# A change to a kernel

A Trainium2 kernel in raw Bass. Each change is traced through the code before it is run; then its result is given, and at the end why.

## The inputs

The reference program's inputs, by name, type and shape:

~~~text
L0_attn_x: float32 [4, 1024, 512]
L0_attn_qkv_w: float32 [1536, 512]
L0_attn_qkv_norm_w: float32 [512]
L0_attn_proj_w: float32 [512, 512]
L0_attn_proj_norm_w: float32 [512]
L0_attn_norm_w: float32 [512]
L0_attn_s: float32 [16]
L0_ffn_w_gate: float32 [2048, 512]
L0_ffn_w_up: float32 [2048, 512]
L0_ffn_w_down: float32 [512, 2048]
~~~

## The kernel

This version passes the check below. Parts that the changes do not touch are left out, as marked.

~~~python
import numpy as np
import concourse.bass as bass
from concourse import mybir
F32, F16, U32, I32 = mybir.dt.float32, mybir.dt.float16, mybir.dt.uint32, mybir.dt.int32
ALU = mybir.AluOpType
ACT = mybir.ActivationFunctionType
AX = mybir.AxisListType
P = 128
D = 512
KT = D // P
HEADS, HD = 16, 32
HPG = P // HD
GROUPS = HEADS // HPG
BATCH, SEQ = 4, 1024
TOK = BATCH * SEQ
BLK = 512
TPB = BLK // P
BPB = SEQ // BLK
NBLK = TOK // BLK
HALF = 2 * P
HID = 2048
HT = HID // P
NQ = 4
HPQ = HT // NQ
STEPS = 2 * GROUPS
SMALL = 280
LN_EPS, RMS_EPS, OUT_EPS = 1e-5, float(np.finfo(np.float32).eps), 1e-6
MAGIC = 1.5 * 2.0 ** 23
LEAST = 1e-12
X_SCALE = 2.0 ** 10
H_SCALE = 2.0 ** 9
QKV_SCALE = 2.0 ** -4
SCORE_SCALE = 2.0 ** -20
QL_SCALE = 2.0 ** -24
OUT_UNIT = 2.0 ** 32
class Count:
    def __init__(self, nc, name, per, before=0):
        self.sem, self.per, self.before = nc.alloc_semaphore(name), per, before
    def at(self, blk, k):
        if isinstance(blk, int):
            return self.before + self.per * blk + k
        return blk * self.per + (self.before + k)
def schedule():
    tiles = [[(kind, h) for h in range(HPQ * q, HPQ * (q + 1)) for kind in ("G", "U")] for q in range(NQ)]
    down = [[("D", q, c) for c in range(TPB)] for q in range(NQ)]
    def mix(q):
        return [x for n in range(TPB) for x in (*tiles[q][2 * n:2 * n + 2], down[q - 1][n])]
    fill = iter(tiles[0] + mix(1) + mix(2) + tiles[3] + down[2] + down[3])
    def f(n=1):
        return [next(fill) for _ in range(n)]
    seq = [("V", 0), ("V", 1), ("Q", 0), ("K", 0)]
    for s in range(STEPS):
        after = s == GROUPS
        seq += f() + [("SC", s, 0), ("KT", s)]
        seq += [("NR", 0)] * after + f() + [("ZT", 0)] * after + f()
        seq += [("KV", s), ("O", s, 0)] + [("PJ", 0), ("ZT", 1)] * after + [("SC", s, 1)]
        if s + 1 < STEPS:
            seq += [("Q", s + 1), ("K", s + 1)]
        if s + 1 == STEPS:
            seq += [("ST", 0)]
        seq += f() + [("PJ", 1)] * after + f() + [("O", s, 1)]
        if s + 1 == GROUPS:
            seq += [("V", 2), ("NA", 0), ("V", 3), ("NA", 1)]
    seq += f() + [("TX", 0), ("TX", 1), ("NA", 2)] + f() + [("NA", 3)] + f() + [("TH", 0), ("TH", 1), ("NR", 1)]
    seq += f() + [("ZT", 2), ("ST", 1)] + f() + [("PJ", 2), ("ZT", 3), ("TX", 2), ("TX", 3)]
    seq += f() + [("PJ", 3)] + f() + [("TH", 2), ("TH", 3)] + f()
    assert not list(fill)
    return seq
def with_weights(seq):
    at = {n: [] for n in range(NQ * (2 * HPQ + TPB))}
    for piece, ns in PIECE_FILLS.items():
        at[ns[1]].append(("WB", piece))
        for kind, n in zip(("WA", "WH", "WC"), ns):
            for i in range(4):
                at[n + i // 2].append((kind, piece, i))
    quarters = lambda kind, n: [(kind, n, i) for i in range(4)]
    out, fills = [], 0
    for it in seq:
        out += {("V", 0): quarters("WA", 0) + quarters("WA", 1), ("V", 1): [("WN", 0)],
                ("Q", 0): [("WB", 0)] + quarters("WH", 0) + [("WB", 1)] + quarters("WC", 0) + [("WP", 0)],
                ("K", 0): quarters("WH", 1), ("G", 0): quarters("WC", 1)}.get(it, [])
        if it[0] in ("G", "U", "D"):
            out += sorted(at[fills], key=lambda x: x[1])
            fills += 1
        out.append(it)
    for q in range(NQ):
        for kind, it in (("gate", ("G", HPQ * q)), ("up", ("U", HPQ * q)), ("down", ("D", q, 0))):
            assert out.index(("WC", PIECES.index((kind, q)), 3)) < out.index(it), (kind, q)
    for n in range(2, len(PIECES)):
        assert out.index(("WC", n - 2, 3)) < out.index(("WA", n, 0)), n
    return out
SEQUENCE = schedule()
PIECES = [("gate", 0), ("up", 0), ("gate", 1), ("up", 1), ("down", 0), ("gate", 2), ("up", 2), ("down", 1),
          ("gate", 3), ("up", 3), ("down", 2), ("down", 3)]
PIECE_FILLS = {2: (1, 3, 3), 3: (3, 5, 6), 4: (6, 8, 9), 5: (8, 10, 11), 6: (13, 15, 16), 7: (16, 18, 19),
               8: (21, 23, 24), 9: (25, 27, 28), 10: (30, 32, 33), 11: (35, 37, 38)}
SEQUENCE_0 = with_weights(SEQUENCE)
FIRST_TILES = [("ST", 0), ("TX", 0), ("TX", 1), ("TH", 0), ("TH", 1),
               ("ST", 1), ("TX", 2), ("TX", 3), ("TH", 2), ("TH", 3)]
DVE_PIECES = 5
Y_ADDS = [it for it in SEQUENCE if it[0] in ("D", "PJ")]
POOLED = [it for it in SEQUENCE if it[0] in ("V", "Q", "K", "KT", "KV", "ZT", "PJ", "TX", "TH", "D")]
N_SHARED = 4
assert len(POOLED) % N_SHARED == 0
def build(nc, x, qkv_t, proj_t, gate_t, up_t, down_t, qn_w, on_w, pn_w, s_row, s_part, out, spill):
    def sb(name, shape, dt):
        return nc.alloc_sbuf_tensor(name, shape, dt)
    wg = [sb(f"wg_{n}", [P, KT, HID], F16) for n in ("hi", "lo")]
    wu = [sb(f"wu_{n}", [P, KT, HID], F16) for n in ("hi", "lo")]
    wd = [sb(f"wd_{n}", [P, HT, D], F16) for n in ("hi", "lo")]
# ... lines 111 to 119 left out
    z = [arena[:, 7680 + 256 * n:7936 + 256 * n].bitcast(F16).rearrange("p (k t) -> p k t", k=KT)
         for n in range(2)]
    xt = [sb(f"xt_{n}", [P, KT, BLK], F16) for n in ("hi", "lo")]
    ht = [sb(f"ht_{n}", [P, KT, BLK], F16) for n in ("hi", "lo")]
    xin = sb("xin", [P, 2, D], F32)
    v = [sb(f"v_{n}", [P, 2, D], F16) for n in ("hi", "lo")]
    qb = [sb(f"qb_{n}", [P, 2, HPG, P], F16) for n in ("hi", "lo")]
    kf = [sb(f"kf_{n}", [P, HALF], F16) for n in ("hi", "lo")]
    ql = sb("ql", [P, 2, HALF], F32)
    kl = sb("kl", [P, HALF], F32)
    kt = [sb(f"kt_{n}", [P, HALF], F16) for n in ("hi", "lo")]
    kvm = kl[:, :].rearrange("p (c t) -> p c t", c=2)
    state = sb("state", [P, 2, GROUPS, P], F32)
    state1 = sb("state1", [P, P], F32)
    sm = sb("sm", [P, HPG, P], F32)
    smp = [sb(f"sm_{n}", [P, HPG, P], F16) for n in ("hi", "lo")]
    sg = sb("sg", [P, BLK], F32)
    ramp_diff, ramp, ramp_back = sm[:, 2, :], sm[:, 3, :], sg[:, 0:P]
    x_late = wd[0][:, 3 * HPQ:4 * HPQ, :].rearrange("p i n -> p (i n)").bitcast(F32).rearrange("p (c n) -> p c n", c=2)
    max_row = [x_late[:, n % 8 // 4, P * (n % 4):P * (n % 4 + 1)] for n in range(len(PIECES))]
# ... lines 140 to 148 left out
    def table(*shape):
        start = used[0]
        used[0] += int(np.prod(shape))
        assert used[0] <= SMALL
        flat = small[:, start:used[0]]
        return flat if len(shape) == 1 else flat.rearrange("p (a b) -> p a b", a=shape[0])
# ... lines 155 to 158 left out
    pm = table(16)
# ... lines 160 to 176 left out
    banks = [nc.alloc_psum_tensor(f"bank{n}", [P, 512], F32) for n in range(8)]
    b_gate, b_up, b_sc, b_o = banks[0], banks[1], banks[2], banks[3]
    shared = banks[4:8]
    def bank_of(it):
        return shared[POOLED.index(it) % N_SHARED]
    C = lambda name, per, before=0: Count(nc, name, per, before)
    pe = {k: C("pe_" + k, n, b) for k, n, b in (
        ("V", 4, 0), ("Q", 8, 0), ("K", 8, 0), ("KT", 8, 0), ("KV", 8, 0), ("SC", 16, 0), ("O", 16, 0),
        ("ZT", 4, 1), ("PJ", 4, 0), ("TX", 4, 4), ("TH", 4, 4), ("G", 16, 0), ("U", 16, 0), ("D", 16, 0))}
    ac = {k: C("act_" + k, n, b) for k, n, b in (
        ("V", 4, 0), ("Q", 8, 0), ("K", 8, 0), ("KT", 8, 0), ("SM", 16, 0), ("SQ", 4, 0), ("Z", 4, 0),
        ("TX", 4, 4), ("TH", 4, 4), ("SILU", 16, 1), ("GH", 16, 0))}
    ve = {k: C("dve_" + k, n, b) for k, n, b in (
        ("V", 4, 0), ("Q", 8, 1), ("K", 8, 1), ("KT", 8, 1), ("KVM", 8, 1), ("S1", 8, 0), ("S2", 8, 0),
        ("SM", 16, 1), ("SL", 16, 0), ("OUT", 8, 1), ("SUM", 4, 1), ("U", 2, 0), ("ZN", 4, 0), ("Z", 4, 1),
        ("Y", 20, 21), ("XN", 4, 4), ("H", 4, 4), ("TX", 4, 4), ("TH", 4, 4), ("VAR", 2, 2),
        ("GT", 16, 1), ("GL", 16, 1), ("CHAIN", 12, 12), ("KEEP", 1, 0))}
    po = {k: C("pool_" + k, n, b) for k, n, b in (("RS", 2, 2), ("R", 2, 0))}
    ld_x = [C(f"ld_x{n}", 32) for n in range(2)]
    ld_y, st_y = C("ld_y", 16), C("st_y", 64, 16)
    def sem(name):
        return nc.alloc_semaphore(name)
    ld_qn, ld_on, ld_first = sem("ld_qn"), sem("ld_on"), [sem(f"ld_first{c}") for c in range(TPB)]
    ld_tab, ld_proj = sem("ld_tab"), sem("ld_proj")
    ld_qkv = [sem(f"ld_qkv{n}") for n in range(KT)]
    ld_piece = [sem(f"ld_piece{n}") for n in range(2)]
    s_ident, s_pool, s_arg, s_exp, s_mask, s_tab = (sem(n) for n in (
        "ident", "pool_chain", "exponents", "exp", "masked", "tables"))
    s_pro, s_sum, s_tern, s_red, s_all, s_scale, s_whi, s_ones, s_abs, s_clip, s_spill = (sem(n) for n in (
        "pro_chain", "beta_sum", "ternary", "piece_max", "piece_allmax", "piece_scale", "piece_hi",
        "beta_total", "beta_part", "clipped", "max_spilled"))
    s_wlo = {"dve": sem("piece_lo_dve"), "pool": sem("piece_lo_pool")}
    dram = {"gate": gate_t, "up": up_t, "down": down_t}
    def slot(n):
        return stage[:, n % 2, :, :]
    def piece_parts(n):
        kind, q = PIECES[n]
        if kind == "down":
            return [w[:, HPQ * q:HPQ * (q + 1), :] for w in wd]
        return [w[:, :, 512 * q:512 * (q + 1)] for w in (wg if kind == "gate" else wu)]
    def cut(n):
        return (s_wlo["dve"], n + 1) if n < DVE_PIECES else (s_wlo["pool"], n + 1 - DVE_PIECES)
    def raw(c):
        if c < KT:
            return arena[:, 3 * D * c:3 * D * (c + 1)], wq[:, c, :]
        return arena[:, 6144:8192], wp[:, :, :].rearrange("p k n -> p (k n)")
    def x_tile(blk, c):
        return x_late[:, c % 2, :] if ahead(blk) and c >= 2 else xin[:, c % 2, :]
    def ahead(blk):
        return isinstance(blk, int) and blk < 0
    def shared_free(it, blk, executed):
        order = [i for i in POOLED if i in executed]
        n, at = order.index(it), bank_of(it)
# ... lines 230 to 240 left out
    def tensor_item(e, it, blk, executed):
        kind = it[0]
        if kind in ("V", "Q", "K", "KT", "KV", "ZT", "PJ", "TX", "TH", "D"):
# ... lines 244 to 246 left out
            bank = bank_of(it)
        def products(dst, lhs, rhs, start=True, stop=True):
            for n, (a, b) in enumerate(zip(lhs, rhs)):
                last = e.matmul(dst, a, b, start=start and n == 0, stop=stop and n == len(lhs) - 1)
            return last
        if kind == "V":
            c = it[1]
            e.wait_ge(ve["TH"].sem, ve["TH"].at(blk, c + 1 - 4))
            t = slice(P * c, P * (c + 1))
            products(bank[:, :], [ht[n][:, k, t] for k in range(KT) for n in range(2)],
                     [wq[:, k, 2 * D:3 * D] for k in range(KT) for n in range(2)]).then_inc(pe["V"].sem, 1)
        elif kind in ("Q", "K"):
            s = it[1]
            a, j = divmod(s, GROUPS)
            e.wait_ge(ve["TH"].sem, ve["TH"].at(blk, 2 * a + 2 - 4))
            f = (D if kind == "K" else 0) + P * j
            products(bank[:, 0:HALF], [wq[:, k, f:f + P] for k in range(KT) for n in range(2)],
                     [ht[n][:, k, HALF * a:HALF * (a + 1)] for k in range(KT) for n in range(2)])\
                .then_inc(pe[kind].sem, 1)
        elif kind == "KT":
            s = it[1]
            e.wait_ge(ve["K"].sem, ve["K"].at(blk, s + 1))
            for c in range(2):
                last = e.transpose(bank[:, P * c:P * (c + 1)], kl[:, P * c:P * (c + 1)], ident[:, :])
            last.then_inc(pe["KT"].sem, 1)
        elif kind == "SC":
            _, s, c = it
            e.wait_ge(ve["K"].sem, ve["K"].at(blk, s + 1))
            e.wait_ge(ve["SM"].sem, ve["SM"].at(blk, 2 * s + c))
            t = slice(P * c, P * (c + 1))
            products(b_sc[:, :], [kf[0][:, t], kf[0][:, t], kf[1][:, t]],
                     [qb[n][:, c, :, :] for n in (0, 1, 0)]).then_inc(pe["SC"].sem, 1)
        elif kind == "KV":
            s = it[1]
            j = s % GROUPS
            e.wait_ge(ve["KT"].sem, ve["KT"].at(blk, s + 1))
            e.wait_ge(ve["V"].sem, ve["V"].at(blk, 2 * (s // GROUPS) + 2))
            for c in range(2):
                t, f = slice(P * c, P * (c + 1)), slice(P * j, P * (j + 1))
                last = products(bank[:, t], [kt[0][:, t], kt[0][:, t], kt[1][:, t]],
                                [v[n][:, c, f] for n in (0, 1, 0)])
            last.then_inc(pe["KV"].sem, 1)
        elif kind == "O":
            _, s, c = it
# ... lines 291 to 299 left out
            for h in range(HPG):
                f = slice(P * j + HD * h, P * j + HD * (h + 1))
                last = products(b_o[:, P * c + HD * h:P * c + HD * (h + 1)],
                                [smp[0][:, h, :], smp[0][:, h, :], smp[1][:, h, :]],
                                [v[n][:, c, f] for n in (0, 1, 0)], start=False, stop=h == HPG - 1)
            last.then_inc(pe["O"].sem, 1)
        elif kind == "ZT":
            c = it[1]
            e.wait_ge(ve["ZN"].sem, ve["ZN"].at(blk, c + 1))
            for k in range(KT):
                last = e.transpose(bank[:, P * k:P * (k + 1)], o[:, c % 2, P * k:P * (k + 1)], ident[:, :])
            last.then_inc(pe["ZT"].sem, 1)
        elif kind == "PJ":
            c = it[1]
            if c == 0:
                e.wait_ge(s_tern, KT + 1)
            e.wait_ge(ve["Z"].sem, ve["Z"].at(blk, c + 1))
            products(bank[:, :], [z[n][:, k, :] for k in range(KT) for n in range(2)],
                     [wp[:, k, :] for k in range(KT) for n in range(2)]).then_inc(pe["PJ"].sem, 1)
        elif kind in ("TX", "TH"):
            c = it[1]
            made = ve["XN" if kind == "TX" else "H"]
            e.wait_ge(made.sem, made.at(blk, c + 1))
            for k in range(KT):
                last = e.transpose(bank[:, P * k:P * (k + 1)], x_tile(blk, c)[:, P * k:P * (k + 1)], ident[:, :])
            last.then_inc(pe[kind].sem, 1)
        elif kind in ("G", "U"):
            h = it[1]
            if (kind, h) == ("G", 0):
                e.wait_ge(ve["TX"].sem, ve["TX"].at(blk, 0))
            if h % HPQ == 0:
                e.wait_ge(*cut(PIECES.index(("gate" if kind == "G" else "up", h // HPQ))))
            t = slice(P * h, P * (h + 1))
            w, bank, free = (wg, b_gate, ac["SILU"]) if kind == "G" else (wu, b_up, ve["GT"])
            e.wait_ge(free.sem, free.at(blk, h))
            products(bank[:, :], [w[n][:, k, t] for k in range(KT) for n in (0, 0, 1)],
                     [xt[n][:, k, :] for k in range(KT) for n in (0, 1, 0)]).then_inc(pe[kind].sem, 1)
        elif kind == "D":
            _, q, c = it
            e.wait_ge(ve["GL"].sem, ve["GL"].at(blk, HPQ * (q + 1)))
            if c == 0:
                e.wait_ge(*cut(PIECES.index(("down", q))))
            g, t = gated[q % 2], slice(P * c, P * (c + 1))
            products(bank[:, :], [g[n][:, i, t] for i in range(HPQ) for n in (0, 0, 1)],
                     [wd[n][:, HPQ * q + i, :] for i in range(HPQ) for n in (0, 1, 0)]).then_inc(pe["D"].sem, 1)
    def scalar_item(e, it, blk):
        kind = it[0]
        if kind == "V":
            e.wait_ge(pe["V"].sem, pe["V"].at(blk, it[1] + 1))
            e.activation(v[0][:, it[1] % 2, :], bank_of(it)[:, :], ACT.Copy, scale=QKV_SCALE).then_inc(ac["V"].sem, 1)
        elif kind == "Q":
            e.wait_ge(pe["Q"].sem, pe["Q"].at(blk, it[1] + 1))
            for h in range(HPG):
                r = slice(HD * h, HD * (h + 1))
                last = e.activation(qb[0][r, :, h, :], bank_of(it)[r, 0:HALF].rearrange("p (c t) -> p c t", c=2),
                                    ACT.Copy, scale=QKV_SCALE)
            last.then_inc(ac["Q"].sem, 1)
        elif kind == "K":
            e.wait_ge(pe["K"].sem, pe["K"].at(blk, it[1] + 1))
            e.activation(kf[0][:, :], bank_of(it)[:, 0:HALF], ACT.Copy, scale=QKV_SCALE).then_inc(ac["K"].sem, 1)
        elif kind == "KT":
            e.wait_ge(pe["KT"].sem, pe["KT"].at(blk, it[1] + 1))
            e.activation(kt[0][:, :], bank_of(it)[:, 0:HALF], ACT.Copy).then_inc(ac["KT"].sem, 1)
        elif kind == "SC":
            _, s, c = it
            e.wait_ge(ve["SM"].sem, ve["SM"].at(blk, 2 * s + c + 1))
            e.activation(smp[0][:, :, :], sm[:, :, :], ACT.Copy).then_inc(ac["SM"].sem, 1)
        elif kind == "NA":
            c = it[1]
            e.wait_ge(ve["OUT"].sem, ve["OUT"].at(blk, 4 * (c // 2) + 4))
            e.wait_ge(ve["SUM"].sem, ve["SUM"].at(blk, c))
            e.activation(osq[:, :], o[:, c % 2, :], ACT.Square, accum_out=nrm[:, 0, c % 2:c % 2 + 1])\
                .then_inc(ac["SQ"].sem, 1)
        elif kind == "ZT":
            c = it[1]
            e.wait_ge(pe["ZT"].sem, pe["ZT"].at(blk, c + 1))
            e.activation(z[0][:, :, :], bank_of(it)[:, :].rearrange("p (k t) -> p k t", k=KT), ACT.Copy)\
                .then_inc(ac["Z"].sem, 1)
        elif kind in ("TX", "TH"):
            c = it[1]
            dst, scale = (xt, X_SCALE) if kind == "TX" else (ht, 1.0)
            e.wait_ge(pe[kind].sem, pe[kind].at(blk, c + 1))
            e.activation(dst[0][:, :, P * c:P * (c + 1)], bank_of(it)[:, :].rearrange("p (k t) -> p k t", k=KT),
                         ACT.Copy, scale=scale).then_inc(ac[kind].sem, 1)
        elif kind == "G":
            h = it[1]
            q = h // HPQ
            e.wait_ge(pe["G"].sem, pe["G"].at(blk, h + 1))
            e.wait_ge(ve["GL"].sem, ve["GL"].at(blk, h))
            e.activation(sg[:, :], b_gate[:, :], ACT.Silu, scale=sgate[:, q:q + 1]).then_inc(ac["SILU"].sem, 1)
        elif kind == "U":
            h = it[1]
            q = h // HPQ
            e.wait_ge(ve["GT"].sem, ve["GT"].at(blk, h + 1))
            e.activation(gated[q % 2][0][:, h % HPQ, :], sg[:, :], ACT.Copy).then_inc(ac["GH"].sem, 1)
    chain = [0]
    def vector_item(e, it, blk):
        kind = it[0]
        def lo(dst, src, scale, hi, ready, k):
            e.wait_ge(ready.sem, ready.at(blk, k))
            if scale == 1.0:
                return e.tensor_tensor(dst, src, hi, ALU.subtract)
            return e.scalar_tensor_tensor(out=dst, in0=src, scalar=scale, in1=hi, op0=ALU.mult, op1=ALU.subtract)
        def link(ins):
            chain[0] += 1
            ins.then_inc(ve["CHAIN"].sem, 1)
            e.wait_ge(ve["CHAIN"].sem, ve["CHAIN"].at(blk, chain[0]))
        if kind == "V":
            c = it[1] % 2
            lo(v[1][:, c, :], bank_of(it)[:, :], QKV_SCALE, v[0][:, c, :], ac["V"], it[1] + 1).then_inc(ve["V"].sem, 1)
        elif kind == "Q":
            s = it[1]
            b = bank_of(it)
            for h in range(HPG):
                r = slice(HD * h, HD * (h + 1))
                lo(qb[1][r, :, h, :], b[r, 0:HALF].rearrange("p (c t) -> p c t", c=2), QKV_SCALE,
                   qb[0][r, :, h, :], ac["Q"], s + 1)
            e.tensor_tensor(ql[:, s % 2, :].rearrange("p (c t) -> p c t", c=2),
                            b[:, 0:HALF].rearrange("p (c t) -> p c t", c=2),
                            lam_q[:, s % GROUPS, :].unsqueeze(1).to_broadcast([P, 2, P]), ALU.mult)\
                .then_inc(ve["Q"].sem, 1)
        elif kind == "K":
            s = it[1]
            b = bank_of(it)
            lo(kf[1][:, :], b[:, 0:HALF], QKV_SCALE, kf[0][:, :], ac["K"], s + 1)
            e.tensor_tensor(kl[:, :].rearrange("p (c t) -> p c t", c=2),
                            b[:, 0:HALF].rearrange("p (c t) -> p c t", c=2),
                            lam_k[:, s % GROUPS, :].unsqueeze(1).to_broadcast([P, 2, P]), ALU.mult)\
                .then_inc(ve["K"].sem, 1)
        elif kind == "KT":
            s = it[1]
            lo(kt[1][:, :], bank_of(it)[:, 0:HALF], 1.0, kt[0][:, :], ac["KT"], s + 1).then_inc(ve["KT"].sem, 1)
        elif kind == "SC":
            _, s, c = it
            j, k = s % GROUPS, 2 * s + c + 1
            e.wait_ge(pe["SC"].sem, pe["SC"].at(blk, k))
            e.tensor_tensor(sm[:, :, :], b_sc[:, :].rearrange("p (h t) -> p h t", h=HPG),
                            mask[:, HPG * j:HPG * (j + 1), :], ALU.mult).then_inc(ve["SM"].sem, 1)
            lo(smp[1][:, :, :], sm[:, :, :], 1.0, smp[0][:, :, :], ac["SM"], k).then_inc(ve["SL"].sem, 1)
        elif kind == "KV":
            s = it[1]
            a, j = divmod(s, GROUPS)
            e.wait_ge(pe["KV"].sem, pe["KV"].at(blk, s + 1))
            e.scalar_tensor_tensor(out=kvm, in0=bank_of(it)[:, 0:HALF].rearrange("p (c t) -> p c t", c=2),
                                   scalar=part[:, 5, j:j + 1], in1=diag[:, :].unsqueeze(1).to_broadcast([P, 2, P]),
# ... lines 445 to 451 left out
        elif kind == "O":
# ... lines 453 to 455 left out
            a, j = divmod(s, GROUPS)
            e.wait_ge(pe["O"].sem, pe["O"].at(blk, 2 * s + 2))
            e.wait_ge(pe["ZT"].sem, pe["ZT"].at(blk, 2 * a))
            e.tensor_tensor(o[:, :, P * j:P * (j + 1)].rearrange("p c (h d) -> p c h d", h=HPG),
                            b_o[:, 0:HALF].rearrange("p (c h d) -> p c h d", c=2, h=HPG),
                            head[:, 3, HPG * j:HPG * (j + 1)].unsqueeze(1).unsqueeze(3).to_broadcast([P, 2, HPG, HD]),
                            ALU.mult).then_inc(ve["OUT"].sem, 1)
        elif kind == "NA":
            c = it[1]
            e.wait_ge(ac["SQ"].sem, ac["SQ"].at(blk, c + 1))
            e.tensor_tensor_reduce(out=osq[:, :], in0=osq[:, :], in1=on2_b[:, :], scale=1.0, scalar=0.0,
                                   op0=ALU.mult, op1=ALU.add, accum_out=nrm[:, 1, c % 2:c % 2 + 1])\
# ... lines 468 to 478 left out
        elif kind == "ZT":
            c = it[1]
            lo(z[1][:, :, :], bank_of(it)[:, :].rearrange("p (k t) -> p k t", k=KT), 1.0, z[0][:, :, :],
               ac["Z"], c + 1).then_inc(ve["Z"].sem, 1)
        elif kind in ("PJ", "D"):
            c, k = it[-1], Y_ADDS.index(it)
# ... lines 485 to 488 left out
            e.wait_ge(ve["Y"].sem, ve["Y"].at(blk, k))
            e.scalar_tensor_tensor(out=y[:, c, :], in0=bank_of(it)[:, :],
                                   scalar=beta[:, 8:9] if kind == "PJ" else cd[:, it[1]:it[1] + 1],
                                   in1=y[:, c, :], op0=ALU.mult, op1=ALU.add).then_inc(ve["Y"].sem, 1)
# ... lines 493 to 521 left out
        elif kind == "TH":
            c = it[1]
            lo(ht[1][:, :, P * c:P * (c + 1)], bank_of(it)[:, :].rearrange("p (k t) -> p k t", k=KT), 1.0,
               ht[0][:, :, P * c:P * (c + 1)], ac["TH"], c + 1).then_inc(ve["TH"].sem, 1)
        elif kind == "U":
            h = it[1]
            q = h // HPQ
            e.wait_ge(pe["U"].sem, pe["U"].at(blk, h + 1))
            e.wait_ge(ac["SILU"].sem, ac["SILU"].at(blk, h + 1))
            e.scalar_tensor_tensor(out=sg[:, :], in0=b_up[:, :], scalar=cu[:, q:q + 1], in1=sg[:, :],
                                   op0=ALU.mult, op1=ALU.mult).then_inc(ve["GT"].sem, 1)
            lo(gated[q % 2][1][:, h % HPQ, :], sg[:, :], 1.0, gated[q % 2][0][:, h % HPQ, :], ac["GH"], h + 1)\
                .then_inc(ve["GL"].sem, 1)
    def pool_item(e, it, blk):
        if it[0] == "ST":
            e.wait_ge(ve["VAR"].sem, ve["VAR"].at(blk, it[1] + 1))
            e.tensor_tensor(rs[:, :, :], var_ab[:, 0:2, :], mhalf[:, :].rearrange("p (a b) -> p a b", a=2), ALU.pow)\
                .then_inc(po["RS"].sem, 1)
        elif it[0] == "NR":
            e.wait_ge(ve["U"].sem, ve["U"].at(blk, it[1] + 1))
            e.tensor_tensor(nrm[:, 4, :], nrm[:, 3, :], mhalf[:, 0:2], ALU.pow).then_inc(po["R"].sem, 1)
    def rows(start, n):
        return slice(start, start + n) if isinstance(start, int) else bass.ds(start, n)
    def load_x(e, blk, row, c):
        if ahead(blk):
            e.dma_start(x_tile(blk, c), x[rows(row + P * c, P), :]).then_inc(ld_first[c], 16)
            return
        e.wait_ge(pe["TH"].sem, pe["TH"].at(blk, c - 1))
        e.dma_start(xin[:, c % 2, :], x[rows(row + P * c, P), :]).then_inc(ld_x[c % 2].sem, 16)
    def blocks(e, body):
        body(0)
        with e.Fori(1, NBLK) as blk:
            body(blk)
    with nc.Block() as block:
        @block.sync
        def _(e):
            e.sem_inc(st_y.sem, st_y.before)
            for c in range(TPB):
                load_x(e, -1, 0, c)
            e.dma_start(qn_b[:, :], qn_w.partition_broadcast(P)).then_inc(ld_qn, 16)
            for c in range(KT):
                e.dma_start(raw(c)[0], qkv_t[:, 1536 * c:1536 * (c + 1)]).then_inc(ld_qkv[c], 16)
            def load_piece(n):
                kind, q = PIECES[n]
                if n >= 2:
                    e.wait_ge(*cut(n - 2))
                e.dma_start(slot(n), dram[kind][q, :, :, :]).then_inc(ld_piece[n % 2], 16)
            e.dma_start(raw(KT)[0], proj_t).then_inc(ld_proj, 16)
            def spread_max(n):
                e.wait_ge(s_red, n + 1)
                e.dma_start(spill[n, :], pm[:, n]).then_inc(s_spill, 16)
                e.wait_ge(s_spill, 16 * (n + 1))
                e.dma_start(max_row[n], spill[n, :].partition_broadcast(P)).then_inc(s_all, 16)
            for n in range(2):
                load_piece(n)
            e.dma_start(on2_b[:, :], on_w.partition_broadcast(P)).then_inc(ld_on, 16)
            e.dma_start(op_b[:, :], pn_w.partition_broadcast(P)).then_inc(ld_on, 16)
            def body(blk):
                if isinstance(blk, int):
                    e.wait_ge(s_tern, KT)
                e.wait_ge(st_y.sem, st_y.at(blk, 0))
                e.dma_start(y[:, :, :], x[rows(blk * BLK, BLK), :].rearrange("(c p) n -> p c n", p=P))\
                    .then_inc(ld_y.sem, 16)
                if isinstance(blk, int):
                    for n in range(len(PIECES)):
                        spread_max(n)
                        if n >= 1 and n + 1 < len(PIECES):
                            load_piece(n + 1)
                row = (blk + 1) % NBLK * BLK
                for c in range(TPB):
                    load_x(e, blk, row, c)
                for c in range(TPB):
                    k = max(n for n, it in enumerate(Y_ADDS) if it[-1] == c) + 1
                    e.wait_ge(ve["Y"].sem, ve["Y"].at(blk, k))
                    e.dma_start(out[rows(blk * BLK + P * c, P), :], y[:, c, :]).then_inc(st_y.sem, 16)
            blocks(e, body)
            e.wait_ge(st_y.sem, st_y.at(NBLK, 0))
        @block.gpsimd
        def _(e):
            done = [0]
            def link(ins):
                done[0] += 1
                ins.then_inc(s_pool, 1)
                e.wait_ge(s_pool, done[0])
# ... lines 606 to 625 left out
            for h in range(HEADS):
                last = e.tensor_scalar(mask[:, h, :], ramp_diff, head[:, 0, h:h + 1], head[:, 1, h:h + 1],
                                       ALU.mult, ALU.add)
                if h + 1 == HEADS // 2:
                    pool_item(e, FIRST_TILES[5], -1)
            last.then_inc(s_arg, 1)
            for n in range(2):
                e.memset(qb[n][:, :, :, :].bitcast(U32), 0)
            e.memset(state[:, 0, :, :], 0.0)
            for n in range(NBLK):
                bound = 0.0 if n % BPB == 0 else float(np.finfo(np.float32).max)
                e.memset(keep[:, 0, n:n + 1], -bound)
                e.memset(keep[:, 1, n:n + 1], bound)
            e.wait_ge(s_exp, 1)
            e.affine_select(out=mask[:, :, :], in_=mask[:, :, :], compare_op=ALU.is_ge, fill=0.0, base=0,
                            pattern=[[0, HEADS], [1, P]], channel_multiplier=-1).then_inc(s_mask, 1)
            def body(blk):
                for it in SEQUENCE_0 if isinstance(blk, int) else SEQUENCE:
                    if it[0] == "WP":
                        e.wait_ge(s_clip, KT)
                        w = raw(KT)[0]
                        link(e.tensor_scalar(w, w, beta[:, 5:6], MAGIC, ALU.mult, ALU.add))
                        e.tensor_scalar(w, w, MAGIC + 1.0, MAGIC - 1.0, ALU.min, ALU.max).then_inc(s_clip, 1)
                    elif it[0] == "WC" and it[1] >= DVE_PIECES:
                        _, n, i = it
                        e.wait_ge(s_whi, 4 * n + i + 1)
                        hi_part, lo_part = piece_parts(n)
                        last = e.tensor_tensor(lo_part[:, i, :], slot(n)[:, i, :], hi_part[:, i, :], ALU.subtract)
                        if i == 3:
                            last.then_inc(cut(n)[0], 1)
                    else:
                        pool_item(e, it, blk)
            blocks(e, body)
        @block.scalar
        def _(e):
# ... lines 661 to 663 left out
            def weight_sum(c):
                src, dst = raw(c)
                e.wait_ge(ld_qkv[c] if c < KT else ld_proj, 16)
                e.activation(dst, src, ACT.Abs, accum_out=beta[:, 12 + c:13 + c] if c < KT else beta[:, 1:2])\
                    .then_inc(s_abs, 1)
            def unmagic(c):
                src, dst = raw(c)
                e.wait_ge(s_clip, c + 1)
                e.activation(dst, src, ACT.Copy, bias=-MAGIC).then_inc(s_tern, 1)
            for it in FIRST_TILES[:3]:
                scalar_item(e, it, -1)
# ... lines 675 to 699 left out
            def body(blk):
                for it in SEQUENCE_0 if isinstance(blk, int) else SEQUENCE:
                    if it[0] == "WH":
                        _, n, i = it
                        e.wait_ge(s_scale, n + 1)
                        last = e.activation(piece_parts(n)[0][:, i, :], slot(n)[:, i, :], ACT.Copy, scale=ws[:, n:n + 1])
                        if n >= DVE_PIECES:
                            last = e.activation(slot(n)[:, i, :], slot(n)[:, i, :], ACT.Copy, scale=ws[:, n:n + 1])
                        last.then_inc(s_whi, 1)
                    elif it[0] == "WP":
                        unmagic(KT)
                    scalar_item(e, it, blk)
# ... lines 712 to 727 left out
        def _(e):
            done = [0]
            def link(ins):
                done[0] += 1
                ins.then_inc(s_pro, 1)
                e.wait_ge(s_pro, done[0])
# ... lines 734 to 741 left out
            def power(a, b):
                link(e.tensor_scalar(am[:, a:b], am[:, a:b], LEAST, None, ALU.max))
                link(e.tensor_scalar(p2[:, a:b].bitcast(U32), am[:, a:b].bitcast(U32), 0x7F800000, None, ALU.bitwise_and))
                link(e.reciprocal(ip[:, a:b], p2[:, a:b]))
# ... lines 746 to 752 left out
            link(e.tensor_reduce(beta[:, 15:16], raw(KT - 1)[0], axis=AX.X, op=ALU.add, apply_absolute_value=True))
            e.wait_ge(s_abs, KT - 1)
            e.tensor_reduce(beta[:, 0:1], beta[:, 12:16], axis=AX.X, op=ALU.add).then_inc(s_sum, 1)
            e.wait_ge(s_ones, 1)
            link(e.tensor_scalar(beta[:, 2:3], b_gate[:, 0:1], 1.0 / (3 * D * D), 1e-5, ALU.mult, ALU.max))
            link(e.reciprocal(beta[:, 4:5], beta[:, 2:3]))
            for c in range(KT):
                if c == KT - 1:
                    e.wait_ge(s_ones, 2)
                    link(e.tensor_scalar(beta[:, 3:4], b_up[:, 0:1], 1.0 / (D * D), 1e-5, ALU.mult, ALU.max))
                    link(e.reciprocal(beta[:, 5:6], beta[:, 3:4]))
                w = raw(c)[0]
                link(e.tensor_scalar(w, w, beta[:, 4:5], MAGIC, ALU.mult, ALU.add))
                e.tensor_scalar(w, w, MAGIC + 1.0, MAGIC - 1.0, ALU.min, ALU.max).then_inc(s_clip, 1)
            e.sem_inc(ve["CHAIN"].sem, ve["CHAIN"].before - chain[0])
            link(e.tensor_scalar(beta[:, 6:7], beta[:, 2:3], p2[:, 12:13], 1.0 / H_SCALE, ALU.mult, ALU.mult))
# ... lines 769 to 772 left out
            def weights(it):
# ... lines 774 to 783 left out
                elif it[0] == "WA":
                    i = it[2]
                    e.wait_ge(ld_piece[n % 2], 16 * (n // 2 + 1))
                    if n and i == 0:
                        e.wait_ge(s_red, n)
                    last = e.tensor_reduce(pm4[:, i:i + 1], slot(n)[:, i, :], axis=AX.X, op=ALU.max,
                                           apply_absolute_value=True)
                    if i == 3:
                        link(last)
                        e.tensor_reduce(pm[:, n:n + 1], pm4[:, :], axis=AX.X, op=ALU.max).then_inc(s_red, 1)
                elif it[0] == "WB":
                    e.wait_ge(s_all, 16 * (n + 1))
                    link(e.tensor_reduce(am[:, n:n + 1], max_row[n], axis=AX.X, op=ALU.max))
                    power(n, n + 1)
                    if kind == "gate":
                        e.tensor_scalar(sgate[:, q:q + 1], p2[:, n:n + 1], 2.0 ** -24, None, ALU.mult)
                        e.tensor_scalar(cu[:, q:q + 1], ip[:, n:n + 1], 2.0 ** -29, None, ALU.mult)
                    if kind == "down":
                        g, u = PIECES.index(("gate", q)), PIECES.index(("up", q))
                        link(e.tensor_scalar(cd[:, q:q + 1], p2[:, g:g + 1], p2[:, u:u + 1], None, ALU.mult))
                        e.tensor_scalar(cd[:, q:q + 1], cd[:, q:q + 1], p2[:, n:n + 1], 2.0 ** -9, ALU.mult, ALU.mult)
                    e.tensor_scalar(ws[:, n:n + 1], ip[:, n:n + 1], 2.0 ** 14, None, ALU.mult).then_inc(s_scale, 1)
                elif it[0] == "WC" and n < DVE_PIECES:
                    i = it[2]
                    e.wait_ge(s_whi, 4 * n + i + 1)
                    hi_part, lo_part = piece_parts(n)
                    last = e.scalar_tensor_tensor(out=lo_part[:, i, :], in0=slot(n)[:, i, :], scalar=ws[:, n:n + 1],
                                                  in1=hi_part[:, i, :], op0=ALU.mult, op1=ALU.subtract)
                    if i == 3:
                        last.then_inc(cut(n)[0], 1)
            def body(blk):
                chain[0] = 0
                if not isinstance(blk, int):
                    e.wait_ge(ve["S2"].sem, ve["S2"].at(blk, 0))
                    e.tensor_scalar(state[:, 0, :, :].rearrange("p j n -> p (j n)"),
                                    state[:, 0, :, :].rearrange("p j n -> p (j n)"),
                                    keep[:, 0, bass.ds(blk, 1)], keep[:, 1, bass.ds(blk, 1)], ALU.max, ALU.min)\
                        .then_inc(ve["KEEP"].sem, 1)
                    e.wait_ge(ve["KEEP"].sem, ve["KEEP"].at(blk, 0))
                for it in SEQUENCE_0 if isinstance(blk, int) else SEQUENCE:
                    if it[0][0] == "W":
# ... lines 825 to 829 left out
def kernel(L0_attn_x, L0_attn_qkv_w, L0_attn_qkv_norm_w, L0_attn_proj_w, L0_attn_proj_norm_w,
# ... lines 831 to 833 left out
    def a(t):
        return np.asarray(t)
# ... lines 836 to 849 left out
    aps = [nc.dram_tensor(n, t.shape, mybir.dt.from_np(t.dtype), kind="ExternalInput").ap() for n, t in arrays.items()]
    out = nc.dram_tensor("out", (TOK, D), F32, kind="ExternalOutput").ap()
    spill = nc.dram_tensor("spill", (len(PIECES), P), F32).ap()
# ... lines 853 to 856 left out
~~~

## The check

Each version is built for the chip and then run in the instruction-level simulator with its race detector on. The run must end, and the outputs must be finite and agree with the reference within bounds. A version can fail by a data race, a semaphore race, a deadlock, NaN or inf, wrong values, a read of memory that it has not written, or a refusal by the build. The simulator fills memory that was never written with NaN and refuses most reads of bytes that still belong to an earlier tile. The race detector takes semaphore waits and drains, with what follows from them, as order. Queue order serves between TensorE's matmuls and transposes, except in the row-tile case below; on another engine it does not order a compute instruction's write after an earlier compute instruction's read, whatever the distance. It also counts as data races, when nothing orders them, two engines on one PSUM bank and 32-partition quadrant, reads included; two matmuls from different row tiles of one tiling mode into one bank and quadrant; and two Pool instructions in which different Q7 cores both read or both write the same 16 partitions, the cores being counted from each operand's start partition. A wait on an engine's compute instruction covers its earlier compute instructions. Most reads of SBUF or PSUM bytes last written under another tensor's name are refused, padding included.

## Change 1, to the kernel above

~~~diff
--- before.py
+++ after.py
@@ -48,7 +48,7 @@
     fill = iter(tiles[0] + mix(1) + mix(2) + tiles[3] + down[2] + down[3])
     def f(n=1):
         return [next(fill) for _ in range(n)]
-    seq = [("V", 0), ("V", 1), ("Q", 0), ("K", 0)]
+    seq = [("Q", 0), ("K", 0), ("V", 0), ("V", 1)]
     for s in range(STEPS):
         after = s == GROUPS
         seq += f() + [("SC", s, 0), ("KT", s)]
@@ -69,18 +69,24 @@
 def with_weights(seq):
     at = {n: [] for n in range(NQ * (2 * HPQ + TPB))}
     for piece, ns in PIECE_FILLS.items():
-        at[ns[1]].append(("WB", piece))
-        for kind, n in zip(("WA", "WH", "WC"), ns):
+        load, largest, row, scale, cut_at = ns
+        if load is not None:
+            at[load].append(("WL", piece))
+        at[largest + 1].append(("WS", piece))
+        at[row].append(("WR", piece))
+        at[scale].append(("WB", piece))
+        for kind, n in (("WA", largest), ("WH", cut_at), ("WC", cut_at)):
             for i in range(4):
                 at[n + i // 2].append((kind, piece, i))
+    ORDER = ("WL", "WA", "WS", "WR", "WB", "WH", "WC")
     quarters = lambda kind, n: [(kind, n, i) for i in range(4)]
     out, fills = [], 0
     for it in seq:
-        out += {("V", 0): quarters("WA", 0) + quarters("WA", 1), ("V", 1): [("WN", 0)],
-                ("Q", 0): [("WB", 0)] + quarters("WH", 0) + [("WB", 1)] + quarters("WC", 0) + [("WP", 0)],
-                ("K", 0): quarters("WH", 1), ("G", 0): quarters("WC", 1)}.get(it, [])
+        out += {("Q", 0): quarters("WA", 0) + [("WS", 0)] + quarters("WA", 1) + [("WS", 1), ("WR", 0), ("WR", 1)],
+                ("V", 1): [("WB", 0)] + quarters("WH", 0) + [("WB", 1)] + quarters("WH", 1),
+                ("G", 0): quarters("WC", 0) + [("WP", 0), ("WL", 2)] + quarters("WC", 1) + [("WN", 0)]}.get(it, [])
         if it[0] in ("G", "U", "D"):
-            out += sorted(at[fills], key=lambda x: x[1])
+            out += sorted(at[fills], key=lambda x: (x[1], ORDER.index(x[0])))
             fills += 1
         out.append(it)
     for q in range(NQ):
@@ -92,8 +98,9 @@
 SEQUENCE = schedule()
 PIECES = [("gate", 0), ("up", 0), ("gate", 1), ("up", 1), ("down", 0), ("gate", 2), ("up", 2), ("down", 1),
           ("gate", 3), ("up", 3), ("down", 2), ("down", 3)]
-PIECE_FILLS = {2: (1, 3, 3), 3: (3, 5, 6), 4: (6, 8, 9), 5: (8, 10, 11), 6: (13, 15, 16), 7: (16, 18, 19),
-               8: (21, 23, 24), 9: (25, 27, 28), 10: (30, 32, 33), 11: (35, 37, 38)}
+PIECE_FILLS = {2: (None, 1, 2, 3, 3), 3: (1, 2, 4, 5, 5), 4: (5, 6, 8, 9, 9), 5: (7, 9, 11, 12, 12),
+               6: (11, 13, 15, 16, 16), 7: (15, 16, 18, 19, 19), 8: (19, 22, 24, 25, 25),
+               9: (22, 25, 27, 28, 28), 10: (28, 30, 32, 33, 33), 11: (31, 34, 36, 37, 37)}
 SEQUENCE_0 = with_weights(SEQUENCE)
 FIRST_TILES = [("ST", 0), ("TX", 0), ("TX", 1), ("TH", 0), ("TH", 1),
                ("ST", 1), ("TX", 2), ("TX", 3), ("TH", 2), ("TH", 3)]
@@ -123,11 +130,12 @@
     ht = [sb(f"ht_{n}", [P, KT, BLK], F16) for n in ("hi", "lo")]
     xin = sb("xin", [P, 2, D], F32)
     v = [sb(f"v_{n}", [P, 2, D], F16) for n in ("hi", "lo")]
-    qb = [sb(f"qb_{n}", [P, 2, HPG, P], F16) for n in ("hi", "lo")]
-    kf = [sb(f"kf_{n}", [P, HALF], F16) for n in ("hi", "lo")]
+    q_parts = sb("q_parts", [P, 2, HALF], F16)
+    k_parts = sb("k_parts", [P, 2, HALF], F16)
+    q_stack, k_stack = (sb(n, [3 * HD, HPG, HALF], F16) for n in ("q_stack", "k_stack"))
     ql = sb("ql", [P, 2, HALF], F32)
     kl = sb("kl", [P, HALF], F32)
-    kt = [sb(f"kt_{n}", [P, HALF], F16) for n in ("hi", "lo")]
+    kt = [k_parts[:, n, :] for n in range(2)]
     kvm = kl[:, :].rearrange("p (c t) -> p c t", c=2)
     state = sb("state", [P, 2, GROUPS, P], F32)
     state1 = sb("state1", [P, P], F32)
@@ -184,13 +192,13 @@
         ("V", 4, 0), ("Q", 8, 0), ("K", 8, 0), ("KT", 8, 0), ("KV", 8, 0), ("SC", 16, 0), ("O", 16, 0),
         ("ZT", 4, 1), ("PJ", 4, 0), ("TX", 4, 4), ("TH", 4, 4), ("G", 16, 0), ("U", 16, 0), ("D", 16, 0))}
     ac = {k: C("act_" + k, n, b) for k, n, b in (
-        ("V", 4, 0), ("Q", 8, 0), ("K", 8, 0), ("KT", 8, 0), ("SM", 16, 0), ("SQ", 4, 0), ("Z", 4, 0),
+        ("V", 4, 0), ("Q", 16, 0), ("K", 16, 0), ("KT", 8, 0), ("SM", 16, 0), ("SQ", 4, 0), ("Z", 4, 0),
         ("TX", 4, 4), ("TH", 4, 4), ("SILU", 16, 1), ("GH", 16, 0))}
     ve = {k: C("dve_" + k, n, b) for k, n, b in (
         ("V", 4, 0), ("Q", 8, 1), ("K", 8, 1), ("KT", 8, 1), ("KVM", 8, 1), ("S1", 8, 0), ("S2", 8, 0),
         ("SM", 16, 1), ("SL", 16, 0), ("OUT", 8, 1), ("SUM", 4, 1), ("U", 2, 0), ("ZN", 4, 0), ("Z", 4, 1),
         ("Y", 20, 21), ("XN", 4, 4), ("H", 4, 4), ("TX", 4, 4), ("TH", 4, 4), ("VAR", 2, 2),
-        ("GT", 16, 1), ("GL", 16, 1), ("CHAIN", 12, 12), ("KEEP", 1, 0))}
+        ("GT", 16, 1), ("GL", 16, 1), ("CHAIN", 28, 28), ("KEEP", 1, 0))}
     po = {k: C("pool_" + k, n, b) for k, n, b in (("RS", 2, 2), ("R", 2, 0))}
     ld_x = [C(f"ld_x{n}", 32) for n in range(2)]
     ld_y, st_y = C("ld_y", 16), C("st_y", 64, 16)
@@ -272,10 +280,12 @@
         elif kind == "SC":
             _, s, c = it
             e.wait_ge(ve["K"].sem, ve["K"].at(blk, s + 1))
+            e.wait_ge(ac["K"].sem, ac["K"].at(blk, 2 * (s + 1)))
             e.wait_ge(ve["SM"].sem, ve["SM"].at(blk, 2 * s + c))
             t = slice(P * c, P * (c + 1))
-            products(b_sc[:, :], [kf[0][:, t], kf[0][:, t], kf[1][:, t]],
-                     [qb[n][:, c, :, :] for n in (0, 1, 0)]).then_inc(pe["SC"].sem, 1)
+            for h in range(HPG):
+                last = e.matmul(b_sc[:, P * h:P * (h + 1)], k_stack[:, h, t], q_stack[:, h, t], start=True, stop=True)
+            last.then_inc(pe["SC"].sem, 1)
         elif kind == "KV":
             s = it[1]
             j = s % GROUPS
@@ -347,19 +357,19 @@
         if kind == "V":
             e.wait_ge(pe["V"].sem, pe["V"].at(blk, it[1] + 1))
             e.activation(v[0][:, it[1] % 2, :], bank_of(it)[:, :], ACT.Copy, scale=QKV_SCALE).then_inc(ac["V"].sem, 1)
-        elif kind == "Q":
-            e.wait_ge(pe["Q"].sem, pe["Q"].at(blk, it[1] + 1))
+        elif kind in ("Q", "K"):
+            parts = q_parts if kind == "Q" else k_parts
+            e.wait_ge(pe[kind].sem, pe[kind].at(blk, it[1] + 1))
+            e.activation(parts[:, 0, :], bank_of(it)[:, 0:HALF], ACT.Copy, scale=QKV_SCALE).then_inc(ac[kind].sem, 1)
+            stack, at = (q_stack, (0, 2)) if kind == "Q" else (k_stack, (0, 1))
+            e.wait_ge(ac[kind].sem, ac[kind].at(blk, 2 * it[1] + 1))
             for h in range(HPG):
-                r = slice(HD * h, HD * (h + 1))
-                last = e.activation(qb[0][r, :, h, :], bank_of(it)[r, 0:HALF].rearrange("p (c t) -> p c t", c=2),
-                                    ACT.Copy, scale=QKV_SCALE)
-            last.then_inc(ac["Q"].sem, 1)
-        elif kind == "K":
-            e.wait_ge(pe["K"].sem, pe["K"].at(blk, it[1] + 1))
-            e.activation(kf[0][:, :], bank_of(it)[:, 0:HALF], ACT.Copy, scale=QKV_SCALE).then_inc(ac["K"].sem, 1)
+                for g in at:
+                    last = e.activation(stack[HD * g:HD * (g + 1), h, :], parts[HD * h:HD * (h + 1), 0, :], ACT.Copy)
+            last.then_inc(ac[kind].sem, 1)
         elif kind == "KT":
             e.wait_ge(pe["KT"].sem, pe["KT"].at(blk, it[1] + 1))
-            e.activation(kt[0][:, :], bank_of(it)[:, 0:HALF], ACT.Copy).then_inc(ac["KT"].sem, 1)
+            e.activation(kt[0], bank_of(it)[:, 0:HALF], ACT.Copy).then_inc(ac["KT"].sem, 1)
         elif kind == "SC":
             _, s, c = it
             e.wait_ge(ve["SM"].sem, ve["SM"].at(blk, 2 * s + c + 1))
@@ -410,10 +420,9 @@
         elif kind == "Q":
             s = it[1]
             b = bank_of(it)
+            link(lo(q_parts[:, 1, :], b[:, 0:HALF], QKV_SCALE, q_parts[:, 0, :], ac["Q"], 2 * s + 1))
             for h in range(HPG):
-                r = slice(HD * h, HD * (h + 1))
-                lo(qb[1][r, :, h, :], b[r, 0:HALF].rearrange("p (c t) -> p c t", c=2), QKV_SCALE,
-                   qb[0][r, :, h, :], ac["Q"], s + 1)
+                e.tensor_copy(q_stack[HD:2 * HD, h, :], q_parts[HD * h:HD * (h + 1), 1, :])
             e.tensor_tensor(ql[:, s % 2, :].rearrange("p (c t) -> p c t", c=2),
                             b[:, 0:HALF].rearrange("p (c t) -> p c t", c=2),
                             lam_q[:, s % GROUPS, :].unsqueeze(1).to_broadcast([P, 2, P]), ALU.mult)\
@@ -421,14 +430,16 @@
         elif kind == "K":
             s = it[1]
             b = bank_of(it)
-            lo(kf[1][:, :], b[:, 0:HALF], QKV_SCALE, kf[0][:, :], ac["K"], s + 1)
+            link(lo(k_parts[:, 1, :], b[:, 0:HALF], QKV_SCALE, k_parts[:, 0, :], ac["K"], 2 * s + 1))
+            for h in range(HPG):
+                e.tensor_copy(k_stack[2 * HD:3 * HD, h, :], k_parts[HD * h:HD * (h + 1), 1, :])
             e.tensor_tensor(kl[:, :].rearrange("p (c t) -> p c t", c=2),
                             b[:, 0:HALF].rearrange("p (c t) -> p c t", c=2),
                             lam_k[:, s % GROUPS, :].unsqueeze(1).to_broadcast([P, 2, P]), ALU.mult)\
                 .then_inc(ve["K"].sem, 1)
         elif kind == "KT":
             s = it[1]
-            lo(kt[1][:, :], bank_of(it)[:, 0:HALF], 1.0, kt[0][:, :], ac["KT"], s + 1).then_inc(ve["KT"].sem, 1)
+            lo(kt[1], bank_of(it)[:, 0:HALF], 1.0, kt[0], ac["KT"], s + 1).then_inc(ve["KT"].sem, 1)
         elif kind == "SC":
             _, s, c = it
             j, k = s % GROUPS, 2 * s + c + 1
@@ -567,11 +578,6 @@
                     e.wait_ge(*cut(n - 2))
                 e.dma_start(slot(n), dram[kind][q, :, :, :]).then_inc(ld_piece[n % 2], 16)
             e.dma_start(raw(KT)[0], proj_t).then_inc(ld_proj, 16)
-            def spread_max(n):
-                e.wait_ge(s_red, n + 1)
-                e.dma_start(spill[n, :], pm[:, n]).then_inc(s_spill, 16)
-                e.wait_ge(s_spill, 16 * (n + 1))
-                e.dma_start(max_row[n], spill[n, :].partition_broadcast(P)).then_inc(s_all, 16)
             for n in range(2):
                 load_piece(n)
             e.dma_start(on2_b[:, :], on_w.partition_broadcast(P)).then_inc(ld_on, 16)
@@ -582,18 +588,25 @@
                 e.wait_ge(st_y.sem, st_y.at(blk, 0))
                 e.dma_start(y[:, :, :], x[rows(blk * BLK, BLK), :].rearrange("(c p) n -> p c n", p=P))\
                     .then_inc(ld_y.sem, 16)
-                if isinstance(blk, int):
-                    for n in range(len(PIECES)):
-                        spread_max(n)
-                        if n >= 1 and n + 1 < len(PIECES):
-                            load_piece(n + 1)
                 row = (blk + 1) % NBLK * BLK
-                for c in range(TPB):
+                for c in range(2):
                     load_x(e, blk, row, c)
-                for c in range(TPB):
-                    k = max(n for n, it in enumerate(Y_ADDS) if it[-1] == c) + 1
-                    e.wait_ge(ve["Y"].sem, ve["Y"].at(blk, k))
-                    e.dma_start(out[rows(blk * BLK + P * c, P), :], y[:, c, :]).then_inc(st_y.sem, 16)
+                for it in SEQUENCE_0 if isinstance(blk, int) else SEQUENCE:
+                    kind, n = it[:2]
+                    if kind == "TH" and n < 2:
+                        load_x(e, blk, row, n + 2)
+                    elif it in Y_ADDS and all(i[-1] != it[-1] for i in Y_ADDS[Y_ADDS.index(it) + 1:]):
+                        c = it[-1]
+                        e.wait_ge(ve["Y"].sem, ve["Y"].at(blk, Y_ADDS.index(it) + 1))
+                        e.dma_start(out[rows(blk * BLK + P * c, P), :], y[:, c, :]).then_inc(st_y.sem, 16)
+                    elif kind == "WL":
+                        load_piece(n)
+                    elif kind == "WS":
+                        e.wait_ge(s_red, n + 1)
+                        e.dma_start(spill[n, :], pm[:, n]).then_inc(s_spill, 16)
+                    elif kind == "WR":
+                        e.wait_ge(s_spill, 16 * (n + 1))
+                        e.dma_start(max_row[n], spill[n, :].partition_broadcast(P)).then_inc(s_all, 16)
             blocks(e, body)
             e.wait_ge(st_y.sem, st_y.at(NBLK, 0))
         @block.gpsimd
@@ -629,8 +642,6 @@
                 if h + 1 == HEADS // 2:
                     pool_item(e, FIRST_TILES[5], -1)
             last.then_inc(s_arg, 1)
-            for n in range(2):
-                e.memset(qb[n][:, :, :, :].bitcast(U32), 0)
             e.memset(state[:, 0, :, :], 0.0)
             for n in range(NBLK):
                 bound = 0.0 if n % BPB == 0 else float(np.finfo(np.float32).max)
~~~

### Trace

1. The hunks in order.
 - `schedule`: Q0 and K0 go before V0 and V1, which permutes the first four `POOLED` banks.
 - `with_weights`, `PIECE_FILLS`: new sync items WL, WS, WR; WP and WN move to G0.
 - Buffers: `qb`, `kf`, `kt` are replaced by `q_parts`, `k_parts`, `q_stack`, `k_stack`; `kt` aliases `k_parts`.
 - Counters: ac Q and K go from 8 to 16 per block, CHAIN from 12 to 28.
 - SC: four 96-row matmuls into `b_sc`, plus a wait on ac K.
 - Scalar and vector Q/K: a split, then copies into the stacks.
 - Sync: `spread_max` is dissolved, and loads and stores follow the sequence.
 - Pool: the `qb` memsets go.

2. Space. The old `qb`, `kf` and `kt` take 4096 + 1024 + 1024 = 6144 bytes per partition. The new parts take 2048 and the stacks 2 × 2048, again 6144.

3. Arithmetic. `q_stack` rows 0:32, 32:64, 64:96 hold hi, lo, hi; `k_stack` holds hi, hi, lo. One contraction gives hi·hi + hi·lo + lo·hi, the three old products. For h = 0..3 the outputs are columns 128h to 128h+127 of one bank. Each `start=True` clears bits but not data, as the Trainium skill's PSUM page says, and no output is accumulated later. All matmuls start at row 0, so no row tiles are mixed.

4. Is any stack byte read before a write? Scalar writes groups (0, 2) or (0, 1) for every h over 256 columns; vector writes the remaining group. SC waits `ve["K"].at(blk, s + 1)`, which covers the earlier vector Q and K copies, and `ac["K"].at(blk, 2 * (s + 1))`, which covers scalar's copies for both. The zero memsets are no longer needed, since no head padding remains.

5. Operands. The stack copies start at partitions 0, 32, 64 or 96 with 32 rows and have one tensor input, so the two-input quadrant hazard does not arise. Each changed `lo` (Q, K, KT) starts both inputs at partition 0, one in PSUM.

6. Reads after writes on one engine. Scalar increments ac Q on the split and waits for `2 * it[1] + 1` before the copies: 1 at s=0, 9 at s=4, 15 at s=7. Vector's `lo` waits for the same count and goes through `link` before its copies. Scalar's PSUM read has ended when vector reads the bank.

7. CHAIN: eight Q and eight K links add 16, and 12 + 16 = 28. The prologue's `sem_inc` tops up to 28, so block 0 starts at 29 and the last block ends at 28 + 8·28 = 252. The per-block reset `chain[0] = 0` agrees.

8. Does `kt` overwrite `k_parts` too soon? Scalar KT writes `k_parts[:, 0]` after its own copies read it, and scalar queue order would not serve. PE runs SC(s,0) before KT(s); SC waits for both ac K increments, and scalar KT waits on pe KT, so those reads are over. Vector's `lo` read is covered by KT's wait on ve K. Vector KT writes `k_parts[:, 1]` after ac KT, which follows pe KT and hence ve K. Closed.

9. The next step's writes. K(s+1) overwrites what KV(s) reads, but PE issues K(s+1) after KV(s), and scalar waits on pe K; the wait covers the earlier TensorE instructions. Vector follows through ac K. For `q_parts`, PE Q(s+1) comes after SC(s,0), whose waits cover all readers. For the stacks, SC(s,1) precedes Q(s+1). At a block edge SC(7,1) precedes Q0 in the same way.

10. V after K: KV still waits for ve V, 2 at s=0. Scalar's V write follows pe V, after the last block's O on PE. `shared_free` is partly left out; its visible start derives the order from `POOLED`, whose length is unchanged. PE's first s_tern wait and WN's body are left out and are not judged.

11. Piece order. WC of pieces 2 to 11 ends at fills 4, 6, 10, 13, 17, 20, 26, 29, 34, 38. First uses are fills 8, 9, 10, 20, 21, 22, 32, 33, 40, 44; the tie at 10 is emitted before D. WL for pieces 3 to 11 stands at 1, 5, 7, 11, 15, 19, 22, 28, 31, each after WC of n-2 (0, 4, 6, 10, 13, 17, 20, 26, 29). WL 2 follows `quarters("WC", 0)` at G0. So `load_piece` waits only on earlier work.

12. Could sync stall the others? WS0 needs s_red 1 and WS1 needs s_red 2, both from WA before Q0. WR0 and WR1 precede WB0 and WB1 at V1. Late x loads: TH0 issues tile 2 after pe TH(blk, 1), before TX2's work. The final stores sit at the D(3, c) items. No cycle appears.

13. WP at G0: pool and scalar still count `s_clip` KT then KT + 1, and PJ0 waits for `s_tern` KT + 1 much later. The z overlay on the arena follows at ZT, after PE waits on ac SILU that cover scalar's unmagic.

14. `s_spill`: WS0 and WS1 are both issued before WR0 waits for 16. Can spill 1 meet that wait? The Trainium skill's DMA page warns that two in-flight DMAs on one semaphore can fill each other's count, and that one queue does not complete in order. On hardware this is a real weakness. For later pieces WR n precedes WS n+1, so only pieces 0 and 1 are exposed.

15. Whether the check reports step 14 depends on how it orders increments of DMAs from one queue. The kernel before the change already puts max_row 0 and max_row 1 on `s_all` with WB0 waiting for 16, ordered by no completion of max_row 0. That version passes, so the detector evidently accepts successive increments from the sync queue in at least that case. This does not prove the new case, so a doubt stays open. A transfer of 512 bytes spaced by vector's reductions makes finite, right data likely.

16. Forecast: the aliased `kt` write, the riskiest new access, is closed by `e.wait_ge(ac["K"].sem, ac["K"].at(blk, 2 * (s + 1)))` ahead of KT on PE. A semaphore race on `s_spill` is the one possible failure, and a pass is the likelier outcome.

Verdict before the run: it passes the check (chance of passing: 62 in 100).

### Result

The version failed with a semaphore race.

~~~text
SemaphoreRace: SP (I-79) waits for semaphore $185 max_spilled >= 16, which can be met by SP (I-75) (incremented it to 16) and also by SP (I-77) (incremented it to 32): on hardware the wait may pass after either.
~~~

## Trying a fix

Step 14 found this fault: I-75 is piece 0's spill, I-77 piece 1's, and I-79 is `WR` 0's wait on `max_spilled` for 16. The order of the five `WS`/`WR` items at `("Q", 0)` sets it off; `WR` 0 must precede `WS` 1.

~~~diff
--- before.py
+++ after.py
@@ -83,5 +83,5 @@
     out, fills = [], 0
     for it in seq:
-        out += {("Q", 0): quarters("WA", 0) + [("WS", 0)] + quarters("WA", 1) + [("WS", 1), ("WR", 0), ("WR", 1)],
+        out += {("Q", 0): quarters("WA", 0) + [("WS", 0)] + quarters("WA", 1) + [("WR", 0), ("WS", 1), ("WR", 1)],
                 ("V", 1): [("WB", 0)] + quarters("WH", 0) + [("WB", 1)] + quarters("WH", 1),
                 ("G", 0): quarters("WC", 0) + [("WP", 0), ("WL", 2)] + quarters("WC", 1) + [("WN", 0)]}.get(it, [])
~~~

Spill 1 is now issued after the wait for 16, so its increment is safe. For the first two pieces the `spread_max` order returns: max_row 0, spill 1, wait for 32, max_row 1, which passed with both rows on `s_all`. Two semaphores for the spills would have left the two rows back to back. No count or space changes, and `WR` 0 needs only `WS` 0. A fault hidden behind this one, in left-out lines, remains the risk. Chance of passing: 72 in 100.

The patched version passed the check.

The pass confirms that `("WR", 0)` ahead of `("WS", 1)` removes the race; the patched version was not run on a chip. It cures the fault; it gives up the overlap of the first two spills and puts spill 1 and its wait back between the two row fetches. "the five `WS`/`WR` items" is wrong: the list holds four. A semaphore per spill would also close this wait; the forecast's objection to it, over `s_all`, no run tested.

## Why change 1 failed

An increment that a wait did not count is safe when it is ordered after the wait or after the increments that were counted. The Trainium skill's DMA page gives the reason: a second DMA's engine completions can fill the first one's count. A chip is therefore exposed too: `max_row[0]` could be fetched from a `spill` row not fully landed (not run). The removed `spread_max` waited between its spills; in change 1 spill 1's increment was ordered after neither.

The trace in hindsight. Step 15 went wrong. Step 14 had the pair, but step 15 set it against `max_row` 0 and 1, "ordered by no completion of max_row 0", and inferred that "the detector evidently accepts successive increments from the sync queue".

The printed `spread_max` contradicts the analogy. Between the two `max_row` DMAs SP issued `spill[1, :]` and waited `e.wait_ge(s_spill, 16 * (n + 1))`. That wait likely supplied the order: by the Trainium skill's DMA page, a completion increment lands only after every earlier write from the same DMA engine, so spill 1's full count covers `max_row[0]` on the engines that spill 1 uses. Change 1 issued spill 1 ahead of `max_row` 0, so `WB` 0's wait for 16 on `s_all` lost that order as well, which step 15 missed; no message reports it. For `s_spill` itself the old code waited for 16 before it issued the second increment, so it offered no precedent.

Step 15's remark that a 512-byte transfer makes right data likely answers another question: a semaphore race fails without wrong data. Step 12 looked only for stalls in the new WS/WR order. The fills in step 11 and the CHAIN total in step 7 hold.

To carry over. When a helper that issues a DMA, waits for it and continues is split into separately scheduled items, check that a second DMA on the same semaphore is issued after the first one's wait, or that something else orders its increment after the increments which that wait counts. Before citing a passing precedent, list every wait between its two increments.
